# A change to a kernel

A Trainium2 kernel in raw Bass. Each change is traced through the code before it is run; then its result is given, and at the end why.

## The inputs

From the reference program:

~~~python
kernel_name = 'mk_vit_tower_cls_d4_tok_img1024_r4_e944b1'
~~~

The reference program's inputs, by name, type and shape:

~~~text
x: float32 [8, 256, 256, 1]
cls_tok: float32 [1, 1, 256]
L0_tok_Wa: float32 [1024, 1]
L0_tok_ba: float32 [1]
L0_tok_Wd1: float32 [3072, 3]
L0_tok_bd1: float32 [3]
L0_tok_Wd2: float32 [12288, 3]
L0_tok_bd2: float32 [3]
L0_tok_Wd3: float32 [49152, 3]
L0_tok_bd3: float32 [3]
L0_attn_Wk: float32 [64, 256]
L0_attn_Wv: float32 [64, 256]
L0_attn_Wq: float32 [64, 256]
L0_attn_Wg: float32 [1, 256]
L0_attn_bg: float32 [1]
L0_attn_Wo: float32 [256, 64]
L0_ffn_norm_scale: float32 [256]
L0_ffn_w_router: float32 [8, 256]
L0_ffn_w_up: float32 [8, 1024, 256]
L0_ffn_w_down: float32 [8, 256, 512]
L1_attn_Wq_down: float32 [256, 1024]
L1_attn_Wk_down: float32 [256, 1024]
L1_attn_Wv_down: float32 [256, 1024]
L1_attn_Wq_up_c: float32 [64, 8]
L1_attn_Wq_up_e: float32 [64, 8]
L1_attn_Wk_up_c: float32 [64, 8]
L1_attn_Wk_up_e: float32 [64, 8]
L1_attn_Wv_up: float32 [64, 16]
L1_attn_Wc: float32 [256, 256]
L1_ffn_w_router: float32 [16, 256]
L1_ffn_gate_up_proj: float32 [16, 256, 1024]
L1_ffn_down_proj: float32 [16, 512, 256]
L1_ffn_w_gate: float32 [512, 256]
L1_ffn_w_up: float32 [512, 256]
L1_ffn_w_down: float32 [256, 512]
L2_attn_Win_f: float32 [1024, 256]
L2_attn_convw_f: float32 [512, 4]
L2_attn_convb_f: float32 [512]
L2_attn_Wx_f: float32 [80, 512]
L2_attn_Wdt_f: float32 [512, 16]
L2_attn_bdt_f: float32 [512]
L2_attn_Alog_f: float32 [512, 32]
L2_attn_Dp_f: float32 [512]
L2_attn_Wout_f: float32 [256, 512]
L2_attn_ln_g_f: float32 [256]
L2_attn_ln_b_f: float32 [256]
L2_attn_Win_b: float32 [1024, 256]
L2_attn_convw_b: float32 [512, 4]
L2_attn_convb_b: float32 [512]
L2_attn_Wx_b: float32 [80, 512]
L2_attn_Wdt_b: float32 [512, 16]
L2_attn_bdt_b: float32 [512]
L2_attn_Alog_b: float32 [512, 32]
L2_attn_Dp_b: float32 [512]
L2_attn_Wout_b: float32 [256, 512]
L2_attn_ln_g_b: float32 [256]
L2_attn_ln_b_b: float32 [256]
L2_attn_Wfuse: float32 [256, 512]
L2_attn_bfuse: float32 [256]
L2_ffn_gate_w: float32 [8, 256]
L2_ffn_down_w: float32 [8, 64, 256]
L2_ffn_down_b: float32 [8, 64]
L2_ffn_up_w: float32 [8, 256, 64]
L2_ffn_up_b: float32 [8, 256]
L3_attn_W_Q: float32 [256, 256]
L3_attn_W_K: float32 [256, 256]
L3_attn_W_V: float32 [256, 256]
L3_attn_W_K_prime: float32 [256, 256]
L3_attn_W_O: float32 [256, 256]
L3_attn_alpha: float32 []
L3_ffn_router_w: float32 [32, 256]
L3_ffn_router_b: float32 [32]
L3_ffn_weights1: float32 [32, 256, 64]
L3_ffn_bias1: float32 [32, 64]
L3_ffn_weights2: float32 [32, 64, 256]
L3_ffn_bias2: float32 [32, 256]
~~~

## The kernel

This version passes the check below. Parts that the changes do not touch are left out, as marked.

~~~python
from contextlib import ExitStack
import numpy as np
import concourse.bass as bass
from concourse import mybir
F32 = mybir.dt.float32
BF16 = mybir.dt.bfloat16
U32 = mybir.dt.uint32
ALU = mybir.AluOpType
ACT = mybir.ActivationFunctionType
AX = mybir.AxisListType.X
P = 128
B = 8
D = 256
C = D // P
IMG = 256
T = IMG + 1
TP = 3 * P
BANK = 512
# ... lines 19 to 24 left out
def signal(nc, ctx, name):
    return ctx.enter_context(nc.semaphore(name))
class Link:
    def __init__(self, eng, sem):
        self.eng, self.sem, self.i, self.per, self.k, self.done = eng, sem, None, 0, 0, 0
    def __call__(self, ins):
        ins.then_inc(self.sem, 1)
        self.k += 1
        at = self.done + self.k
        self.eng.wait_ge(self.sem, at if self.i is None else self.i * self.per + at)
    def enter(self, i, per):
        self.done, self.k, self.i, self.per = self.done + self.k, 0, i, per
    def leave(self, rounds):
        assert self.k == self.per, (self.k, self.per)
# ... lines 39 to 50 stand in the diff
    with nc.Block() as block:
        @block.sync
        def _(sp):
            sp.dma_start(k.cls[:], cls_tok).then_inc(k.loads, 16)
            sp.wait_ge(k.loads, 16)
        @block.vector
        def _(dve):
            nc.vector.memset(k.ones[:], 1.0)
            nc.vector.memset(k.mean[:], 1.0 / D)
            nc.vector.memset(k.eps[:, 0:1], 1e-5)
            nc.vector.memset(k.eps[:, 1:2], 1e-6)
            nc.vector.memset(k.xb[:], 0.0)
            nc.vector.memset(k.ident[:], 0.0).then_inc(k.const_set, 1)
        @block.gpsimd
        def _(pool):
            pool.wait_ge(k.const_set, 1)
            nc.gpsimd.affine_select(out=k.ident[:], in_=k.ident[:], compare_op=ALU.not_equal, fill=1.0,
                                    base=0, pattern=[[-1, P]], channel_multiplier=1).then_inc(k.const_set, 1)
            pool.wait_ge(k.const_set, 2)
def section_tokens(nc, k, img, wa, wd, tok_b):
    rows = [IMG >> l for l in range(4)]
# ... lines 72 to 77 stand in the diff
        lo = sb("lo", [P, BB, cols[1], rows[0]])
# ... lines 79 to 91 left out
        sums = ctx.enter_context(nc.psum_tensor("tok_sums", [P, BANK], F32))
        back = nc.dram_tensor("tok_back", [B, D, IMG], F32).ap()
# ... lines 94 to 100 stand in the diff
                sp.dma_start(pix[:], img).then_inc(img_in, 16)
                for g in range(4):
                    for l in (1, 2, 3):
                        sp.dma_start(w[l][G * g:G * g + G], wd[l]).then_inc(w_in, 16)
                    sp.dma_start(wca[G * g:G * g + G], wa).then_inc(w_in, 16)
                sp.dma_start(bias[:], tok_b.partition_broadcast(P)).then_inc(w_in, 16)
                for bb in range(BB):
                    sp.wait_ge(rec_done, bb + 1)
                    sp.dma_start(back_out[bb], pix[:, bb].rearrange("p r n -> p (r n)")).then_inc(out_done, 16)
                sp.wait_ge(out_done, 16 * BB)
                for c in range(C):
                    sp.dma_start(k.h[:, c, :, 1:T], back_in[c]).then_inc(tok_in, 16)
                sp.wait_ge(tok_in, 16 * C)
            @block.tensor
            def _(pe):
                pe.wait_ge(dots, 1)
                nc.tensor.matmul(sums[:, 0:20], group[:], part[:], start=True, stop=True).then_inc(summed, 1)
            @block.scalar
            def _(act):
                act.wait_ge(logits, 1)
                nc.scalar.activation(ex[:], lg[:], ACT.Exp).then_inc(exped, 1)
            @block.vector
            def _(dve):
# ... lines 124 to 150 left out
                for j, l in enumerate((3, 2, 1)):
                    n = 3 * cols[l] * rows[l]
                    for bb in range(BB):
                        for s in range(3):
                            at = j * 6 + bb * 3 + s
# ... lines 156 to 181 left out
                for bb in range(BB):
                    nc.vector.tensor_scalar_mul(low[3][:, bb], low[3][:, bb], ex[:, 18 + bb:19 + bb])
                    for j, l in enumerate((3, 2, 1)):
                        for s in range(3):
                            at = j * 6 + bb * 3 + s
                            last = nc.vector.tensor_scalar_mul(det[l][:, bb, s], det[l][:, bb, s], ex[:, at:at + 1])
                link(last)
                for l in (3, 2, 1):
# ... lines 190 to 199 left out
                    for bb in range(BB):
                        L, Hh = lo[:, bb, 0:R, 0:2 * N], hi[:, bb, 0:R, 0:2 * N]
                        nc.vector.tensor_tensor(dst[:, bb, 0::2, :], L, Hh, ALU.add)
                        last = nc.vector.tensor_tensor(dst[:, bb, 1::2, :], L, Hh, ALU.subtract)
                        if l == 1:
                            last.then_inc(rec_done, 1)
# ... lines 206 to 230 stand in the diff
            if use and i >= 2:
# ... lines 232 to 234 left out
            use(B - 1)
# ... lines 236 to 267 stand in the diff
            if use:
                dve.wait_ge(k.ln_free, i + 2)
                use(i)
    return tensor, scalar, vector
def section_memory(nc, k, wqv, wk, wg, bg, wo):
    M = 64
# ... lines 274 to 279 stand in the diff
        w_qv, w_k = sb("wqv", [P, C, 2 * M]), sb("wk", [P, C, M])
        w_g, w_gd = sb("wg", [P, C]), sb("wgd", [P, C, B * B])
        w_o, nbg = sb("wo", [M, D]), sb("nbg", [P, 1])
# ... lines 283 to 289 left out
        p_s, p_r = ps("ps", [P, BANK]), ps("pr", [P, BANK])
# ... lines 291 to 303 stand in the diff
                    pool.wait_ge(s["decays"], i + 1)
                    for t in range(2):
                        part = dec[:, i % 2, t * T:t * T + P]
                        ins = nc.gpsimd.affine_select(out=part, in_=part, compare_op=ALU.is_ge, fill=0.0, base=0,
                                                      pattern=[[1, P]], channel_multiplier=-1)
                    ins.then_inc(s["masked"], 1)
            @block.tensor
            def _(pe):
# ... lines 312 to 332 left out
                def spread(i):
# ... lines 334 to 341 left out
                    nc.tensor.matmul(p_c[:, 0:T], pick[:, i, :], cum[:], start=True, stop=True).then_inc(s["spread"], 1)
# ... lines 343 to 382 left out
            def _(act):
# ... lines 384 to 419 left out
            def _(dve):
# ... lines 421 to 451 left out
                for i in range(B):
                    weigh(i)
                    if i:
                        add(i - 1)
# ... lines 456 to 462 stand in the diff
def attention_slots(A, fold):
# ... lines 464 to 466 left out
    if fold:
# ... lines 468 to 470 left out
    for u in range(-2, U + 2):
# ... lines 472 to 496 left out
        if 0 <= u + 1 < U:
            use("m", u + 1)
# ... lines 499 to 509 stand in the diff
        wq, wk = sb("wq", [P, QS, C, G * P]), sb("wk", [P, A, C, G * P])
# ... lines 511 to 527 left out
        rp = sb("rp", [P, 3, T]) if rope else None
# ... lines 529 to 531 left out
        ring = ps("ring", [P, RING, 2, BANK])
# ... lines 533 to 541 stand in the diff
        def read_out(eng, *key):
            eng.wait_ge(free[order[key] % RING], order[key] // RING + 1)
        def bank(*key):
            return ring[:, order[key] % RING]
        def released(ins, *key):
            ins.then_inc(free[order[key] % RING], 1)
# ... lines 548 to 553 left out
        with nc.Block() as block:
            @block.sync
            def _(sp):
                ld = lambda dst, src: sp.dma_start(dst, src).then_inc(s["w_in"], 16)
                if fold:
                    for j in range(3):
                        ld(fd[:, j], fold[j])
                    ld(fu[:], fold[3])
                else:
                    ld(wq[:, 0], w_q)
                    ld(wk[:, 0], w_k)
                    ld(wv[:], w_v)
                    if A == 2:
                        ld(wk[:, 1], w_k2)
                ld(wo[:], w_o)
                ld(cst[:], con["cst"][:, 0:2])
                ld(maskf[:], con["mask"])
                ld(ind[:], con["ind"])
                if rope:
# ... lines 573 to 578 stand in the diff
                    pool.wait_ge(k.ln_free, i + 2)
                    if i >= 2:
                        read_out(pool, "v", i - 2)
                    nc.gpsimd.tensor_copy(xl[:, i % 2], k.x[:, :, i, T - 1:T].broadcast_to([P, C, HEADS])).then_inc(s["xl_in"], 1)
# ... lines 583 to 613 left out
            def _(pe):
# ... lines 615 to 661 left out
                def scores(u, a, jp):
# ... lines 663 to 677 left out
                    for t in range(2):
                        for o in range(2):
                            if row:
                                j = 2 * jp + o
                                r = slice(32 * j, 32 * j + 32)
                                at, w = (t * P, (t + 1) * P) if causal else (t * 256, 256)
                                ins1 = nc.tensor.matmul(dst1[:, o, at:at + w], q[r, b1, t * P:t * P + P], kk[r, b1, a, 0:w], start=not causal, stop=not causal or t == 1)
                        for o in range(2):
                            if col:
                                j = 2 * (1 - jp) + o
                                r = slice(32 * j, 32 * j + 32)
                                at, q0 = (t * 256, t * P) if causal else (t * 256, 0)
# ... lines 690 to 716 left out
                def values(u, a):
# ... lines 718 to 879 left out
            def _(dve):
# ... lines 881 to 993 left out
                for u in range(-2, U + 2):
# ... lines 995 to 1013 left out
                    if u >= G and g == 1:
                        take_last_spread(i - 1)
# ... lines 1016 to 1030 stand in the diff
        w_in, w_x = sb("win", [P, C, 2 * DI]), sb("wx", [P, DJ, 2 * NS_ + RK])
# ... lines 1032 to 1053 left out
        py = ps("py", [P, 2, BANK])
        pm = k.ln_ps
# ... lines 1056 to 1063 stand in the diff
            return u - B * d
        def one_state(n):
            return eyeb[:, n:n + 1].broadcast_to([3 * NS_, P])
        def units(eng, body):
# ... lines 1068 to 1077 left out
        def per_unit(eng, sem, u, per):
            n = [0]
            def link(ins):
                n[0] += 1
                assert n[0] <= per
                ins.then_inc(sem, 1)
                eng.wait_ge(sem, u * per + n[0])
            return link
        with nc.Block() as block:
            @block.sync
            def _(sp):
                f, b = dirs
                first = ((w_in[:], f["win"]), (cols[:, 0], f["cols"]), (w_x[:], f["wx"]), (w_dt[2 * NS_:], f["wdt"]), (a_n[:, 0], f["alog"]),
                         (a_n[:, 1], b["alog"]), (cols[:, 1], b["cols"]), (w_out[:, 0], f["wout"]), (w_out[:, 1], b["wout"]), (w_fu[:], f["wfu"]), (lnc[:, 0, 0:2], f["ln"]),
# ... lines 1092 to 1097 stand in the diff
                for dst, src in ((w_in[:], b["win"]), (w_x[:], b["wx"]), (w_dt[2 * NS_:], b["wdt"])):
                    sp.dma_start(dst, src).then_inc(s["in_back"], 16)
                sp.wait_ge(s["f_done"], B)
                sp.dma_start(w_fu[:], b["wfu"]).then_inc(s["out_back"], 16)
            @block.gpsimd
            def _(pool):
                pool.wait_ge(k.ln_free, B + 1)
                pool.sem_inc(s["hc_done"], 4)
# ... lines 1106 to 1139 left out
                    def link(ins, w):
                        n[0] += w
                        ins.then_inc(s["soft_link"], w)
                        pool.wait_ge(s["soft_link"], u * 3 * DJ + n[0])
# ... lines 1144 to 1163 left out
                def body(u, v, d, before, after):
                    scanned, summed, c_free = Turn(u, SUB, 4), Turn(u, NCH, 2), Turn(u, NS_, 2)
# ... lines 1166 to 1216 left out
            def _(pe):
# ... lines 1218 to 1273 left out
                def variance(u):
                    pe.wait_ge(s["sqd"], u + 1)
                    for c in range(C):
                        ins = nc.tensor.matmul(pm[:, 1, 0:T], k.mean[:], k.ln_sq[:, c, :], start=(c == 0), stop=(c == C - 1))
                    ins.then_inc(s["var"], 1)
# ... lines 1279 to 1370 left out
            def _(act):
# ... lines 1372 to 1423 left out
                def square(u):
                    act.wait_ge(s["o_out"], u + 1)
                    nc.scalar.activation(k.ln_sq[:], k.ln_cen[:], ACT.Square).then_inc(s["sqd"], 1)
                def root(u):
                    act.wait_ge(s["var"], u + 1)
                    per_unit(act, s["act_tail"], u, 1)(nc.scalar.activation(k.ln_rstd[:], pm[:, 1, 0:T], ACT.Ln, bias=k.eps[:, 0:1]))
                    nc.scalar.activation(pm[:, 1, 0:T], k.ln_rstd[:], ACT.Exp, scale=-0.5).then_inc(s["std"], 1)
# ... lines 1431 to 1451 left out
                def body(u, v, d, before, after):
                    for n in range(NCH):
# ... lines 1454 to 1463 left out
                        for m in range(4):
                            free = Turn(u, SUB, 4)(4 * (n - 1) + m + 1) if n or before is not None else None
# ... lines 1466 to 1527 left out
            def _(dve):
# ... lines 1529 to 1553 left out
                def scale(u):
# ... lines 1555 to 1602 left out
                out_chunk(last, 1, 1, DJ - 1)
# ... lines 1604 to 1613 stand in the diff
        wg, wd, wu = sb("wg", [P, C, E]), sb("wd", [P, C, E * BN]), sb("wu", [P, HC, D])
        bd, bu = sb("bd", [P, HC]), sb("bu", [P, C, E])
        iota = sb("iota", [P, E])
# ... lines 1617 to 1624 left out
        hid = sb("hid", [P, 2, HC, T])
# ... lines 1626 to 1638 stand in the diff
                    if i:
                        pe.wait_ge(s["h_act"], 2 * i + half - 1)
# ... lines 1641 to 1644 left out
                    ins.then_inc(s["h_done"], 1)
                def up(i):
                    pe.wait_ge(s["h_scaled"], i + 1)
# ... lines 1648 to 1662 left out
                nc.tensor.matmul(pl[:, 0:B * E], k.ones[0:B, 0:P], diag[:].rearrange("p b e -> p (b e)"), start=True, stop=True).then_inc(s["spread"], 1)
# ... lines 1664 to 1669 left out
            def _(act):
                ln_scalar(act)
                act.wait_ge(s["sm_in"], 1)
                nc.scalar.activation(ex[:], lg[:], ACT.Exp).then_inc(s["sm_out"], 1)
                act.wait_ge(s["w_in"], 16 * 6)
                for i in range(B):
                    for j in range(HC):
                        if j % 2 == 0:
                            act.wait_ge(s["h_done"], 2 * i + j // 2 + 1)
                        if i >= 2 and j == 0:
                            act.wait_ge(s["y_done"], i - 1)
                        ins = nc.scalar.activation(hid[:, i % 2, j, :], ph[:, j // 2, j % 2, 0:T], ACT.Gelu, bias=bd[:, j:j + 1])
                        if j % 2:
                            ins.then_inc(s["h_act"], 1)
            @block.vector
            def _(dve):
# ... lines 1686 to 1690 left out
                def scale(i):
                    dve.wait_ge(s["h_act"], 2 * i + 2)
                    g = gcol[:, i, :].unsqueeze(2).broadcast_to([P, HC, T])
                    nc.vector.tensor_tensor(hid[:, i % 2], hid[:, i % 2], g, ALU.mult).then_inc(s["h_scaled"], 1)
# ... lines 1695 to 1701 left out
                nc.vector.tensor_scalar_mul(pool_[:], pool_[:], 1.0 / T).then_inc(s["pooled"], 1)
                dve.wait_ge(s["logits"], 1)
                link(nc.vector.tensor_reduce(st[:, 0:1], pl[0:B, 0:E], AX, ALU.max))
                nc.vector.tensor_scalar(lg[:], pl[0:B, 0:E], st[:, 0:1], None, ALU.subtract).then_inc(s["sm_in"], 1)
# ... lines 1706 to 1721 left out
                nc.vector.tensor_tensor(diag[:], wt[:].unsqueeze(1).broadcast_to([B, B, E]), k.ident[0:B, 0:B].unsqueeze(2).broadcast_to([B, B, E]), ALU.mult).then_inc(s["diag_set"], 1)
# ... lines 1723 to 1728 left out
                for c in range(C):
                    ins = nc.vector.tensor_tensor(bprod[:, c], gates, bu[:, c, :].unsqueeze(1).broadcast_to([P, B, E]), ALU.mult)
                link(ins)
                link(nc.vector.tensor_reduce(bias[:], bprod[:], AX, ALU.add))
                for i in range(B):
                    scale(i)
# ... lines 1735 to 1741 stand in the diff
    return min(P, NTOK - m * P)
NTOK = B * T
# ... lines 1744 to 1750 stand in the diff
    NBLK = (K * NTOK + E * (P - 1)) // P
    HID = 512
    J = HID // P
# ... lines 1754 to 1759 stand in the diff
        w_r, rb, sc = sb("wr", [P, C, E]), sb("rb", [P, E]), sb("sc", [P, C])
        iota = sb("iota", [P, 48])
        iorev, k128 = sb("iorev", [P, E]), sb("k128", [P, NCK])
        tri_f, tri = sb("trif", [P, P]), sb("tri", [P, P], BF16)
        oneb = sb("oneb", [P, P], BF16)
        zero, valid = sb("zero", [P, D]), sb("valid", [P, NCK])
# ... lines 1766 to 1776 left out
        rw = sb("rw", [P, C, E + P])
        tok = sb("tok", [P, NCK, 2 * E + D])
        rstd = sb("rstd", [P, 2, 1 + rms, T])
        if rms:
            xn, eps2 = sb("xn", [P, 2, C, T]), sb("eps2", [P, 1])
# ... lines 1782 to 1790 left out
        pu = ps("pu", [P, 2, 2, BANK])
# ... lines 1792 to 1795 left out
# ... lines 1796 to 1809 stand in the diff
        xf, hf = flat(k.x[:]), flat(k.h[:])
        per_chunk = lambda ap: ap.unsqueeze(2).broadcast_to([P, NCK, E])
        per_expert = lambda ap: ap.unsqueeze(1).broadcast_to([P, NCK, E])
# ... lines 1813 to 1820 left out
        with nc.Block() as block:
            @block.sync
            def _(sp):
                sp.dma_start(w_r[:], w_router).then_inc(s["r_in"], 16)
                sp.dma_start(iota[:], k.iota.partition_broadcast(P)).then_inc(s["r_in"], 16)
                sp.dma_start(tri_f[:], k.tri).then_inc(s["r_in"], 16)
                if rms:
                    sp.dma_start(sc[:], scale).then_inc(s["r_in"], 16)
                if top == "one":
                    sp.dma_start(rb[:], b_router.partition_broadcast(P)).then_inc(s["r_in"], 16)
                if shared:
                    sp.dma_start(up[:, WR - 1], w_up[E]).then_inc(s["s_in"], 16)
# ... lines 1833 to 1838 stand in the diff
                        sp.wait_ge(s["y_ps"], b - WR + 1)
                    if shared and b == WR - 1:
                        sp.wait_ge(s["sh_out"], B)
                    e = sp.value_load(eb[0:1, b:b + 1], min_val=0, max_val=E - 1)
                    if glu:
                        sp.dma_start(up[:, v], w_up[bass.ds(e, 1)].rearrange("o p c f -> p (o c) f")).then_inc(wsem[v], 16)
                        sp.dma_start(down[:, v], w_down[bass.ds(e, 1)].rearrange("o p c f -> p (o c) f")).then_inc(wsem[v], 16)
                    else:
                        sp.dma_start(wt[:, v], w_up[bass.ds(e, 1)].rearrange("o p f -> p (o f)")).then_inc(wsem[v], 16)
# ... lines 1848 to 1852 left out
                ahead = WR - 1
# ... lines 1854 to 1862 left out
            def _(pool):
                if rms:
                    for i in range(B):
                        pool.wait_ge(s["xn_set"], i + 1)
                        nc.gpsimd.tensor_tensor(k.h[:, :, i, :], k.h[:, :, i, :], xn[:, i % 2], ALU.add).then_inc(s["skipped"], 1)
                pool.wait_ge(s["zeroed"], 16)
                pool.wait_ge(s["routed"], 1)
                for m in range(NCK):
                    w = chunk_width(m)
                    pool.wait_ge(s["tok_set"], m + 1)
                    for j in range(K):
                        nc.gpsimd.indirect_dma_start(x_dram, bass.IndirectOffsetOnAxis(ap=slot[0:w, j, m:m + 1], axis=0), tok[0:w, m, rows], None).then_inc(scattered, 16)
                for v in range(YR):
                    pool.wait_ge(ysem[v], 16 * len(range(v, NBLK, YR)))
                for m in range(NCK):
                    w = chunk_width(m)
                    if m >= GR:
                        pool.wait_ge(s["mixed"], m - GR + 1)
                    for j in range(K):
                        nc.gpsimd.indirect_dma_start(yg[0:w, m % GR, j, :], None, y_dram, bass.IndirectOffsetOnAxis(ap=slot[0:w, j, m:m + 1], axis=0)).then_inc(gsem[m % GR], 16)
            @block.tensor
            def _(pe):
                def mean(i):
# ... lines 1886 to 1892 stand in the diff
                    if i >= 2:
                        pe.wait_ge(s["log"], i - 1)
                    for c in range(C):
                        ins = nc.tensor.matmul(pu[:, i % 2, 1, 0:T], k.mean[:], sq[i % 2][:, c, :], start=(c == 0), stop=(c == C - 1))
                    ins.then_inc(s["var"], 1)
                def turn_and_route(i):
                    if i == 0:
                        pe.wait_ge(s["rw_set"], 1)
                    for m in chunks_of[i]:
                        w = chunk_width(m)
                        at = slice(m * P, m * P + w)
# ... lines 1904 to 2009 left out
                for m in range(NCK):
# ... lines 2011 to 2017 left out
                    if m >= 2:
                        pe.wait_ge(s["combined"], m - 1)
# ... lines 2020 to 2025 stand in the diff
                def square(i):
# ... lines 2027 to 2042 stand in the diff
                        act.wait_ge(s["turned"], m + 1)
                        nc.scalar.copy(tok[0:w, m, :], pl[0:w, m % 2, 0:2 * E + D]).then_inc(s["tok_out"], 1)
                square(0)
# ... lines 2046 to 2087 left out
                def take_result(b):
# ... lines 2089 to 2091 left out
                    nc.scalar.activation(yo[:, b % YR, :], pl[:, 1, 0:D], ACT.Copy if glu else ACT.Relu).then_inc(s["y_in"], 1)
                    act.wait_ge(s["y_in"], b + 1)
                    act.dma_start(y_dram[b * P:b * P + P], yo[:, b % YR, :]).then_inc(ysem[b % YR], 16)
                if glu:
                    take_rows(0)
                for b in range(NBLK + 1):
                    if b < NBLK:
                        activate(b)
                    if glu and b + 1 < NBLK:
# ... lines 2101 to 2106 stand in the diff
                nc.vector.memset(zero[:], 0.0).then_inc(s["zero_set"], 1)
                nc.vector.memset(keep[:], 1.0)
                nc.vector.memset(oneb[:], 1.0)
                nc.vector.memset(valid[:], 1.0)
                link(nc.vector.memset(lg[:, NCK - 1, :], 0.0))
                nc.vector.memset(keep[:, :, 0:1], 0.0)
# ... lines 2113 to 2118 stand in the diff
                link(nc.vector.tensor_scalar(k128[:], iota[:, 0:NCK], float(P), None, ALU.mult))
                link(nc.vector.memset(valid[0:chunk_width(NCK - 1), NCK - 1:NCK], 1.0))
                if rms:
                    nc.vector.memset(eps2[:], 1e-11)
                for c, (at, eye) in enumerate(((0, E), (P, 0))):
# ... lines 2124 to 2149 stand in the diff
                wl = chunk_width(NCK - 1)
                for part in ((slice(0, P), slice(0, NCK - 1)), (slice(0, wl), slice(NCK - 1, NCK))):
# ... lines 2152 to 2243 left out
                for m in range(NCK):
# ... lines 2245 to 2254 left out
                        dve.wait_ge(s["mixed"], m + 1)
# ... lines 2256 to 2273 stand in the diff
        k.cls = sb("cls", [P, C])
        k.ones = sb("ones", [P, TP])
        k.mean = sb("mean", [P, P])
        k.ident = sb("ident", [P, P])
# ... lines 2278 to 2280 left out
        k.ln_ps = ctx.enter_context(nc.psum_tensor("ln_ps", [P, 2, BANK], F32))
        k.iota, k.tri, k.ctx = a["iota"], a["tri"], ctx
        section_constants(nc, k, a["cls"])
        section_tokens(nc, k, a["img"], a["wa"], [None, a["wd3"], a["wd2"], a["wd1"]], a["tok_b"])
# ... lines 2285 to 2300 stand in the diff
            section_attention(nc, k, "duo", False, 1.0 / DH ** 0.5, con, a["duo_q"], a["duo_k"], a["duo_v"], a["duo_o"],
                              w_k2=a["duo_k2"], alpha=a["duo_alpha"])
        if last >= 8:
            section_sparse(nc, k, "sw", 32, "one", a["sw_wr"], a["sw_w"], None, b_router=a["sw_br"])
        with nc.Block() as block:
            @block.sync
# ... lines 2307 to 2312 stand in the diff
def kmajors(w):
    E, K, M = w.shape
    return np.ascontiguousarray(w.reshape(E, K // P, P, M).transpose(0, 2, 1, 3))
def pad_rows(w):
    M = w.shape[1]
# ... lines 2318 to 2423 left out
~~~

## The check

Each version is built for the chip and then run in the instruction-level simulator with its race detector on. The run must end, and the outputs must be finite and agree with the reference within bounds. A version can fail by a data race, a semaphore race, a deadlock, NaN or inf, wrong values, a read of memory that it has not written, or a refusal by the build. The simulator fills memory that was never written with NaN and refuses most reads of bytes that still belong to an earlier tile.

## Change 1, to the kernel above

~~~diff
--- before.py
+++ after.py
@@ -39,12 +39,18 @@
         self.done, self.k, self.i = self.done + rounds * self.per, 0, None
 def settle(eng, k):
     eng.sem_inc(k.passed, 1)
-def clear(nc, k, sems):
-    with nc.Block() as block:
-        @block.vector
-        def _(dve):
-            for sem in [*sems, *k.shared]:
-                dve.sem_clear(sem)
+SHARED = ("dve_link", "act_link", "pool_link", "ln_free", "ln_mean", "ln_var", "ln_sqd", "ln_cent", "ln_std", "ln_log", "ffn_out")
+def open_section(nc, k, name):
+    k.sems = ExitStack()
+    k.dve_link, k.act_link, k.pool_link, k.ln_free, k.ln_mean, k.ln_var, k.ln_sqd, k.ln_cent, k.ln_std, k.ln_log, k.ffn_out = k.shared = [
+        signal(nc, k.sems, name + "_" + n) for n in SHARED]
+def close_section(k, sems):
+    if k.old is not None:
+        k.old.close()
+    k.old, k.stale = k.sems, [*sems, *k.shared]
+def clear_stale(eng, k):
+    for sem in k.stale:
+        eng.sem_clear(sem)
 class Kit:
     pass
 def section_constants(nc, k, cls_tok):
@@ -72,6 +78,7 @@
     cols = [8 >> l for l in range(4)]
     BB = 2
     G = 32
+    open_section(nc, k, "tokens")
     with ExitStack() as ctx:
         sb = lambda name, shape: ctx.enter_context(nc.sbuf_tensor("tok_" + name, shape, F32))
         pix = sb("pix", [P, BB, cols[0], rows[0]])
@@ -94,7 +101,7 @@
         back_out = back.rearrange("(s b) (q r) n -> s (b q) (r n)", s=BB, r=cols[0])
         back_in = back.rearrange("b (c f) n -> c f b n", c=C)
         sigs = img_in, w_in, dots, summed, logits, exped, rec_done, out_done, tok_in = tuple(
-            signal(nc, ctx, "tok_" + n) for n in ("img_in", "w_in", "dots", "summed", "logits", "exped", "rec_done", "out_done", "tok_in"))
+            signal(nc, k.sems, "tok_" + n) for n in ("img_in", "w_in", "dots", "summed", "logits", "exped", "rec_done", "out_done", "tok_in"))
         with nc.Block() as block:
             @block.sync
             def _(sp):
@@ -206,25 +213,25 @@
                     if l > 1:
                         link(last)
                         link(nc.vector.tensor_scalar_mul(dst[:], dst[:], 0.5))
-        clear(nc, k, sigs)
-def layer_norm(nc, k, block, after=None):
+        close_section(k, sigs)
+def layer_norm(nc, k, block, first=0):
     sq, rstd, ps = [k.ln_sq, k.ln_cen], k.ln_rstd, k.ln_ps
     def tensor(pe, use=None):
         def mean(i):
-            if i:
-                pe.wait_ge(k.ln_cent, i)
+            if i > first:
+                pe.wait_ge(k.ln_cent, i - first)
             for c in range(C):
                 ins = nc.tensor.matmul(ps[:, 0, 0:T], k.mean[:], k.h[:, c, i:i + 1, :], start=(c == 0), stop=(c == C - 1))
             ins.then_inc(k.ln_mean, 1)
         def variance(i):
-            pe.wait_ge(k.ln_sqd, i + 1)
-            if i:
-                pe.wait_ge(k.ln_log, i)
+            pe.wait_ge(k.ln_sqd, i - first + 1)
+            if i > first:
+                pe.wait_ge(k.ln_log, i - first)
             for c in range(C):
                 ins = nc.tensor.matmul(ps[:, 1, 0:T], k.mean[:], sq[i % 2][:, c, :], start=(c == 0), stop=(c == C - 1))
             ins.then_inc(k.ln_var, 1)
-        mean(0)
-        for i in range(B):
+        mean(first)
+        for i in range(first, B):
             if i + 1 < B:
                 mean(i + 1)
             variance(i)
@@ -236,32 +243,32 @@
     def scalar(act):
         act.preload_act_table_set("natural_log_exp_and_others")
         def square(i):
-            act.wait_ge(k.ln_cent, i + 1)
-            if i >= 2:
-                act.wait_ge(k.ln_var, i - 1)
+            act.wait_ge(k.ln_cent, i - first + 1)
+            if i - first >= 2:
+                act.wait_ge(k.ln_var, i - first - 1)
             nc.scalar.activation(sq[i % 2][:], k.x[:, :, i, :], ACT.Square).then_inc(k.ln_sqd, 1)
         def root(i):
-            act.wait_ge(k.ln_var, i + 1)
-            if i:
+            act.wait_ge(k.ln_var, i - first + 1)
+            if i > first:
                 act.wait_ge(k.ln_free, i + 1)
             nc.scalar.activation(rstd[:], ps[:, 1, 0:T], ACT.Ln, bias=k.eps[:, 0:1]).then_inc(k.ln_log, 1)
-            act.wait_ge(k.ln_log, i + 1)
+            act.wait_ge(k.ln_log, i - first + 1)
             nc.scalar.activation(rstd[:], rstd[:], ACT.Exp, scale=-0.5).then_inc(k.ln_std, 1)
-        square(0)
-        for i in range(B):
+        square(first)
+        for i in range(first, B):
             if i + 1 < B:
                 square(i + 1)
             root(i)
     def vector(dve, use=None):
         def center(i):
-            dve.wait_ge(k.ln_mean, i + 1)
+            dve.wait_ge(k.ln_mean, i - first + 1)
             nc.vector.tensor_tensor(k.x[:, :, i, :], k.h[:, :, i, :], ps[:, 0, 0:T].unsqueeze(1).broadcast_to([P, C, T]), ALU.subtract).then_inc(k.ln_cent, 1)
         def normalize(i):
-            dve.wait_ge(k.ln_std, i + 1)
+            dve.wait_ge(k.ln_std, i - first + 1)
             nc.vector.tensor_tensor(k.x[:, :, i, :], k.x[:, :, i, :], rstd[:].unsqueeze(1).broadcast_to([P, C, T]), ALU.mult).then_inc(k.ln_free, 1)
-        dve.sem_inc(k.ln_free, 1)
-        center(0)
-        for i in range(B):
+        dve.sem_inc(k.ln_free, 1 + first)
+        center(first)
+        for i in range(first, B):
             if i + 1 < B:
                 center(i + 1)
             normalize(i)
@@ -274,6 +281,7 @@
     SC = 1.0 / (M ** 0.5) / (T ** 0.5)
     T1 = T - P
     S3 = T + T1
+    open_section(nc, k, "memory")
     with ExitStack() as ctx:
         sb = lambda name, shape: ctx.enter_context(nc.sbuf_tensor("mem_" + name, shape, F32))
         ps = lambda name, shape: ctx.enter_context(nc.psum_tensor("mem_" + name, shape, F32))
@@ -291,13 +299,14 @@
         p_o, p_z = k.ln_ps, p_r
         names = ("w_in w_ready z_done exp_gate gate_one log_gate cum_set turned ccol_set qv_done qv_out keys_done keys_out spread cols decays masked "
                  "scored weighed readed reads_out out_done outed").split()
-        s = {n: signal(nc, ctx, "mem_" + n) for n in names}
+        s = {n: signal(nc, k.sems, "mem_" + n) for n in names}
         ln_tensor, ln_scalar, ln_vector = layer_norm(nc, k, None)
         with nc.Block() as block:
             @block.sync
             def _(sp):
                 for dst, src in ((w_g[:], wg), (nbg[:], bg.partition_broadcast(P)), (w_qv[:], wqv), (w_k[:], wk), (w_o[:], wo)):
                     sp.dma_start(dst, src).then_inc(s["w_in"], 16)
+                clear_stale(sp, k)
             @block.gpsimd
             def _(pool):
                 for i in range(B):
@@ -456,7 +465,7 @@
                     if i + 1 < B:
                         columns(i + 1)
                 add(B - 1)
-        clear(nc, k, s.values())
+        close_section(k, s.values())
 HEADS, DH, G, J4 = 16, 16, 4, 4
 U = B * G
 RING, NB, NE = 3, 6, 4
@@ -499,11 +508,12 @@
             if A == 2:
                 use("lk", u + 1)
     return n
-def section_attention(nc, k, tag, causal, scale, con, w_q, w_k, w_v, w_o, fold=None, rope=None, w_k2=None, alpha=None):
+def section_attention(nc, k, tag, causal, scale, con, w_q, w_k, w_v, w_o, fold=None, rope=None, w_k2=None, alpha=None, normed=0):
     A = 2 if w_k2 is not None else 1
     QS = 2 if rope else 1
     MR = 24 if rope else 16
     SW = 384 if causal else 512
+    open_section(nc, k, tag)
     with ExitStack() as ctx:
         sb = lambda name, shape, dt=F32: ctx.enter_context(nc.sbuf_tensor(tag + "_" + name, shape, dt))
         ps = lambda name, shape: ctx.enter_context(nc.psum_tensor(tag + "_" + name, shape, F32))
@@ -533,9 +543,9 @@
         po = k.ln_ps
         NEGI, SEL = 0, 1
         names = "w_in done built xl_in vl_in kb_in mp_in log_in av_done os_in og_in nlq_in pn_in".split()
-        s = {n: signal(nc, ctx, tag + "_" + n) for n in names}
-        free = [signal(nc, ctx, tag + "_free%d" % n) for n in range(RING)]
-        ln_tensor, ln_scalar, ln_vector = layer_norm(nc, k, None)
+        s = {n: signal(nc, k.sems, tag + "_" + n) for n in names}
+        free = [signal(nc, k.sems, tag + "_free%d" % n) for n in range(RING)]
+        ln_tensor, ln_scalar, ln_vector = layer_norm(nc, k, None, normed)
         order = attention_slots(A, fold)
         def done(eng, *key):
             eng.wait_ge(s["done"], order[key] + 1)
@@ -573,6 +583,7 @@
                     ld(rp[:], rope)
                 if alpha is not None:
                     ld(al[:, 0:1], alpha.partition_broadcast(P))
+                clear_stale(sp, k)
             @block.gpsimd
             def _(pool):
                 def last_token(i):
@@ -1016,15 +1027,16 @@
                         add(i - 1)
                     if 0 <= u + 1 < U:
                         lower_query(u + 1)
-        clear(nc, k, [*s.values(), *free])
+        close_section(k, [*s.values(), *free])
 DI, NS_, RK, KC = 512, 32, 16, 4
 DJ = DI // P
 NQ_ = 8
 QN = NS_ // NQ_
 TU = T + KC - 1
-def section_mamba(nc, k, con, dirs, bfuse):
+def section_mamba(nc, k, con, dirs, bfuse, normed=0):
     UN = 2 * B
     L = T - 1
+    open_section(nc, k, "mamba")
     with ExitStack() as ctx:
         sb = lambda name, shape, dt=F32: ctx.enter_context(nc.sbuf_tensor("ssm_" + name, shape, dt))
         ps = lambda name, shape: ctx.enter_context(nc.psum_tensor("ssm_" + name, shape, F32))
@@ -1056,8 +1068,8 @@
         names = ("w_first w_in w_ready eye_set rates in_back out_back x_in proj_done proj_free lead uc_done xd_done xd_out part_set part_cut stacked last_bc last_out rate_l decay_l sum_l y_last z_last dt_done "
                  "dt_free dt_exp dt_set c_done c_free b_done b_free da_done b_set hc_done y_free ys_done o_done o_out "
                  "sqd var std scaled normed f_done f_out conv_link soft_link soft_low soft_top last_link act_head act_tail").split()
-        s = {n: signal(nc, ctx, "ssm_" + n) for n in names}
-        ln_tensor, ln_scalar, ln_vector = layer_norm(nc, k, None)
+        s = {n: signal(nc, k.sems, "ssm_" + n) for n in names}
+        ln_tensor, ln_scalar, ln_vector = layer_norm(nc, k, None, normed)
         NCH = DJ * QN
         SUB = 4 * NCH
         def image(u, d):
@@ -1092,6 +1104,7 @@
                          (lnc[:, 1, 0:2], b["ln"]), (lnc[:, 0, 2], bfuse), (eye3[:], con["sel"]))
                 for n, (dst, src) in enumerate(first):
                     sp.dma_start(dst, src).then_inc(s["w_first" if n < 2 else "w_in"], 16)
+                clear_stale(sp, k)
                 sp.wait_ge(s["proj_done"], 8 * B)
                 sp.wait_ge(s["xd_done"], B)
                 sp.wait_ge(s["dt_done"], DJ * B)
@@ -1604,10 +1617,11 @@
                 out_last(last)
                 scale(last)
                 add(last, 1)
-        clear(nc, k, s.values())
+        close_section(k, s.values())
 def section_adapters(nc, k, w_g, w_d, b_d, w_u, b_u):
     E, BN = 8, 64
     HC = E * BN // P
+    open_section(nc, k, "adapters")
     with ExitStack() as ctx:
         sb = lambda name, shape, dt=F32: ctx.enter_context(nc.sbuf_tensor("ada_" + name, shape, dt))
         ps = lambda name, shape: ctx.enter_context(nc.psum_tensor("ada_" + name, shape, F32))
@@ -1626,13 +1640,14 @@
         pl = ps("pl", [P, BANK])
         ph = ps("ph", [P, 2, 2, BANK])
         py = k.ln_ps
-        s = {n: signal(nc, ctx, "ada_" + n) for n in "w_in pooled logits sm_in sm_out diag_set spread gates_set h_done h_act h_scaled y_done y_out".split()}
+        s = {n: signal(nc, k.sems, "ada_" + n) for n in "w_in pooled logits sm_in sm_out diag_set spread gates_set h_done h_act h_scaled y_done y_out".split()}
         ln_tensor, ln_scalar, ln_vector = layer_norm(nc, k, None)
         with nc.Block() as block:
             @block.sync
             def _(sp):
                 for dst, src in ((wg[:], w_g), (wd[:], w_d), (wu[:], w_u), (bd[:], b_d), (bu[:], b_u), (iota[:], k.iota[0:E].partition_broadcast(P))):
                     sp.dma_start(dst, src).then_inc(s["w_in"], 16)
+                clear_stale(sp, k)
             @block.tensor
             def _(pe):
                 def down(i, half):
@@ -1735,7 +1750,7 @@
                     if i:
                         add(i - 1)
                 add(B - 1)
-        clear(nc, k, s.values())
+        close_section(k, s.values())
 NTOK = B * T
 NCK = -(-NTOK // P)
 def chunk_width(m):
@@ -1744,7 +1759,7 @@
 NCK = -(-NTOK // P)
 def chunk_width(m):
     return min(P, NTOK - m * P)
-def section_sparse(nc, k, tag, E, top, w_router, w_up, w_down, b_router=None, scale=None, shared=False):
+def section_sparse(nc, k, tag, E, top, w_router, w_up, w_down, b_router=None, scale=None, shared=False, ahead=0):
     K = 2 if top == "softmax2" else 1
     rms = top == "softmax2"
     glu = top != "one"
@@ -1754,6 +1769,7 @@
     WR, XR, YR, GR = (3, 4, 3, 4) if glu else (6, 6, 4, 4)
     XB = 1 if glu else 2
     EH = E // 2 if E > 16 else E
+    open_section(nc, k, tag)
     with ExitStack() as ctx:
         sb = lambda name, shape, dt=F32: ctx.enter_context(nc.sbuf_tensor(tag + "_" + name, shape, dt))
         ps = lambda name, shape: ctx.enter_context(nc.psum_tensor(tag + "_" + name, shape, F32))
@@ -1796,14 +1812,15 @@
         names = ("r_in s_in zero_set zeroed rw_set mean cent sqd var log std free xn_set skipped turned tok_out hot_in ranked gate_in exp_in gate_set "
                  "tok_set routed xt_ps xt_in up_done g_act hid_in ht_ps ht_in y_ps y_in mixed ym_ps combined "
                  "sh_up sh_act sh_hid sh_out sh_add").split()
-        s = {n: signal(nc, ctx, tag + "_" + n) for n in names}
-        wsem = [signal(nc, ctx, tag + "_w_in%d" % v) for v in range(WR)]
-        xsem = [signal(nc, ctx, tag + "_x_in%d" % v) for v in range(XR)]
-        ysem = [signal(nc, ctx, tag + "_y_out%d" % v) for v in range(YR)]
+        s = {n: signal(nc, k.sems, tag + "_" + n) for n in names}
+        wsem = [signal(nc, k.sems, tag + "_w_in%d" % v) for v in range(WR)]
+        xsem = [signal(nc, k.sems, tag + "_x_in%d" % v) for v in range(XR)]
+        ysem = [signal(nc, k.sems, tag + "_y_out%d" % v) for v in range(YR)]
         scattered = signal(nc, k.ctx, tag + "_scattered")
         gsem = [signal(nc, k.ctx, tag + "_g_in%d" % v) for v in range(GR)]
         sq = [k.ln_sq, k.ln_cen]
         rows = slice(E, E + D)
+        ends = {((i + 1) * T - 1) // P: i for i in range(ahead)}
         chunks_of = [[m for m in range(NCK) if (m * P + chunk_width(m) - 1) // T == i] for i in range(B)]
         n_r = 3 + (1 if rms else 0) + (1 if top == "one" else 0)
         flat = lambda ap: ap.rearrange("p c b t -> p c (b t)")
@@ -1833,6 +1850,7 @@
                     sp.dma_start(down[:, WR - 1], w_down[E]).then_inc(s["s_in"], 16)
                 sp.wait_ge(s["zero_set"], 1)
                 sp.dma_start(x_dram.rearrange("(r p) d -> p r d", p=P), zero[:].unsqueeze(1).broadcast_to([P, NBLK, D])).then_inc(s["zeroed"], 16)
+                clear_stale(sp, k)
                 def load_weights(b):
                     v = b % WR
                     if b >= WR:
@@ -1886,7 +1904,7 @@
                     if i >= 2:
                         pe.wait_ge(s["cent"], i - 1)
                     for c in range(C):
-                        ins = nc.tensor.matmul(pu[:, i % 2, 0, 0:T], k.mean[:], k.h[:, c, i, :], start=(c == 0), stop=(c == C - 1))
+                        ins = nc.tensor.matmul(pu[:, i % 2, 0, 0:T], k.mean[:], k.h[:, c, i % B, :], start=(c == 0), stop=(c == C - 1))
                     ins.then_inc(s["mean"], 1)
                 def variance(i):
                     pe.wait_ge(s["sqd"], i + 1)
@@ -2020,6 +2038,11 @@
                     for c in range(C):
                         ins = nc.tensor.transpose(pl[:, m % 2, c * P:c * P + w], src[:, c * P:c * P + P], k.ident[0:w, 0:w])
                     ins.then_inc(s["ym_ps"] if K == 2 else s["mixed"], 1)
+                    if m - 1 in ends:
+                        pe.wait_ge(s["combined"], m)
+                        mean(B + ends[m - 1])
+                    if m - 3 in ends:
+                        variance(B + ends[m - 3])
             @block.scalar
             def _(act):
                 act.preload_act_table_set("natural_log_exp_and_others")
@@ -2027,16 +2050,17 @@
                     act.wait_ge(s["cent"], i + 1)
                     if i >= 2:
                         act.wait_ge(s["var"], i - 1)
-                    nc.scalar.activation(sq[i % 2][:], k.x[:, :, i, :], ACT.Square).then_inc(s["sqd"], 1)
+                    nc.scalar.activation(sq[i % 2][:], k.x[:, :, i % B, :], ACT.Square).then_inc(s["sqd"], 1)
                 def root(i):
                     act.wait_ge(s["var"], i + 1)
                     if i >= 2:
                         act.wait_ge(s["free"], i - 1)
-                    if rms:
+                    if rms and i < B:
                         nc.scalar.activation(rstd[:, i % 2, 1], pu[:, i % 2, 1, 0:T], ACT.Ln, bias=eps2[:, 0:1], scale=1.0 + 1e-6)
                     nc.scalar.activation(rstd[:, i % 2, 0], pu[:, i % 2, 1, 0:T], ACT.Ln, bias=k.eps[:, 0:1]).then_inc(s["log"], 1)
                     act.wait_ge(s["log"], i + 1)
-                    nc.scalar.activation(rstd[:, i % 2], rstd[:, i % 2], ACT.Exp, scale=-0.5).then_inc(s["std"], 1)
+                    r = rstd[:, i % 2] if i < B else rstd[:, i % 2, 0]
+                    nc.scalar.activation(r, r, ACT.Exp, scale=-0.5).then_inc(s["std"], 1)
                 def take_tokens(i):
                     for m in chunks_of[i]:
                         w = chunk_width(m)
@@ -2101,6 +2125,13 @@
                         take_rows(b + 1)
                     if b:
                         take_result(b - 1)
+                if ahead:
+                    act.preload_act_table_set("natural_log_exp_and_others")
+                for i in range(ahead + 1):
+                    if i < ahead:
+                        square(B + i)
+                    if i:
+                        root(B + i - 1)
             @block.vector
             def _(dve):
                 link = Link(dve, k.dve_link)
@@ -2113,6 +2144,25 @@
                 nc.vector.memset(valid[:, NCK - 1:NCK], 0.0)
                 if not glu:
                     nc.vector.memset(ht[64:65, :, :], 1.0)
+                def center(i):
+                    dve.wait_ge(s["mean"], i + 1)
+                    nc.vector.tensor_tensor(k.x[:, :, i % B, :], k.h[:, :, i % B, :], pu[:, i % 2, 0, 0:T].unsqueeze(1).broadcast_to([P, C, T]), ALU.subtract).then_inc(s["cent"], 1)
+                def normalize(i):
+                    dve.wait_ge(s["std"], i + 1)
+                    xb = k.x[:, :, i % B, :]
+                    by = lambda g: rstd[:, i % 2, g].unsqueeze(1).broadcast_to([P, C, T])
+                    if rms and i < B:
+                        if i >= 2:
+                            dve.wait_ge(s["skipped"], i - 1)
+                        nc.vector.tensor_tensor(xn[:, i % 2], xb, by(0), ALU.mult).then_inc(s["xn_set"], 1)
+                        dve.wait_ge(s["xn_set"], i + 1)
+                        for c in range(C):
+                            ins = nc.vector.scalar_tensor_tensor(out=xb[:, c], in0=xb[:, c], scalar=sc[:, c:c + 1], in1=rstd[:, i % 2, 1], op0=ALU.mult, op1=ALU.mult)
+                    else:
+                        ins = nc.vector.tensor_tensor(xb, xb, by(0), ALU.mult)
+                    ins.then_inc(s["free"], 1)
+                center(0)
+                center(1)
                 dve.wait_ge(s["r_in"], 16 * n_r)
                 nc.vector.tensor_copy(tri[:], tri_f[:])
                 nc.vector.tensor_scalar(iorev[:], iota[:, 0:E], -1.0, float(E), ALU.mult, ALU.add)
@@ -2124,26 +2174,8 @@
                     nc.vector.tensor_copy(rw[:, c, at:at + E], w_r[:, c, :])
                     ins = nc.vector.tensor_copy(rw[:, c, eye:eye + P], k.ident[:])
                 ins.then_inc(s["rw_set"], 1)
-                def center(i):
-                    dve.wait_ge(s["mean"], i + 1)
-                    nc.vector.tensor_tensor(k.x[:, :, i, :], k.h[:, :, i, :], pu[:, i % 2, 0, 0:T].unsqueeze(1).broadcast_to([P, C, T]), ALU.subtract).then_inc(s["cent"], 1)
-                def normalize(i):
-                    dve.wait_ge(s["std"], i + 1)
-                    xb = k.x[:, :, i, :]
-                    by = lambda g: rstd[:, i % 2, g].unsqueeze(1).broadcast_to([P, C, T])
-                    if rms:
-                        if i >= 2:
-                            dve.wait_ge(s["skipped"], i - 1)
-                        nc.vector.tensor_tensor(xn[:, i % 2], xb, by(0), ALU.mult).then_inc(s["xn_set"], 1)
-                        dve.wait_ge(s["xn_set"], i + 1)
-                        for c in range(C):
-                            ins = nc.vector.scalar_tensor_tensor(out=xb[:, c], in0=xb[:, c], scalar=sc[:, c:c + 1], in1=rstd[:, i % 2, 1], op0=ALU.mult, op1=ALU.mult)
-                    else:
-                        ins = nc.vector.tensor_tensor(xb, xb, by(0), ALU.mult)
-                    ins.then_inc(s["free"], 1)
-                center(0)
                 for i in range(B):
-                    if i + 1 < B:
+                    if 0 < i < B - 1:
                         center(i + 1)
                     normalize(i)
                 dve.wait_ge(s["tok_out"], NCK)
@@ -2256,18 +2288,20 @@
                     src = pl[:, m % 2, 0:C * P].rearrange("p (c t) -> p c t", c=C)[:, :, 0:w]
                     dst = hf[:, :, m * P:m * P + w]
                     nc.vector.tensor_tensor(dst, dst, src, ALU.add).then_inc(s["combined"], 1)
+                    if m - 1 in ends:
+                        center(B + ends[m - 1])
+                    if m - 4 in ends:
+                        normalize(B + ends[m - 4])
                 dve.wait_ge(s["combined"], NCK)
-        clear(nc, k, [*s.values(), *wsem, *xsem, *ysem])
+                if ahead:
+                    dve.wait_ge(s["free"], B + ahead)
+        close_section(k, [*s.values(), *wsem, *xsem, *ysem])
 def build(nc, a, out, last):
     with ExitStack() as ctx:
         sb = lambda name, shape, dt=F32: ctx.enter_context(nc.sbuf_tensor(name, shape, dt))
         k = Kit()
-        (k.const_set, k.loads, k.dve_link, k.act_link, k.pool_link, k.ln_free, k.ln_mean, k.ln_var, k.ln_sqd, k.ln_cent,
-         k.ln_std, k.ffn_out, k.stored, k.passed) = [signal(nc, ctx, name) for name in (
-             "const_set", "loads", "dve_link", "act_link", "pool_link", "ln_free", "ln_mean", "ln_var", "ln_sqd", "ln_cent",
-             "ln_std", "ffn_out", "stored", "passed")]
-        k.ln_log = signal(nc, ctx, "ln_log")
-        k.shared = [k.dve_link, k.act_link, k.pool_link, k.ln_free, k.ln_mean, k.ln_var, k.ln_sqd, k.ln_cent, k.ln_std, k.ln_log, k.ffn_out]
+        k.const_set, k.loads, k.stored, k.passed = [signal(nc, ctx, name) for name in ("const_set", "loads", "stored", "passed")]
+        k.old, k.stale = None, []
         k.h = sb("h", [P, C, B, T])
         k.x = sb("x", [P, C, B, T])
         k.xb = sb("xb", [P, C, TP])
@@ -2285,16 +2319,16 @@
         if last >= 1:
             section_memory(nc, k, a["mem_wqv"], a["mem_wk"], a["mem_wg"], a["mem_bg"], a["mem_wo"])
         if last >= 2:
-            section_sparse(nc, k, "moe0", 8, "softmax2", a["moe0_r"], a["moe0_up"], a["moe0_down"], scale=a["moe0_scale"])
+            section_sparse(nc, k, "moe0", 8, "softmax2", a["moe0_r"], a["moe0_up"], a["moe0_down"], scale=a["moe0_scale"], ahead=B - 2)
         con = {"cst": a["cst"], "ind": a["ind"], "mask": a["mask"]}
         if last >= 3:
             section_attention(nc, k, "lat", True, 1.0 / DH ** 0.5, con, None, None, None, a["lat_o"],
-                              fold=(a["lat_qd"], a["lat_kd"], a["lat_vd"], a["lat_up"]), rope=a["rope"])
+                              fold=(a["lat_qd"], a["lat_kd"], a["lat_vd"], a["lat_up"]), rope=a["rope"], normed=B - 2)
         if last >= 4:
-            section_sparse(nc, k, "moe1", 16, "sigmoid1", a["moe1_r"], a["moe1_up"], a["moe1_down"], shared=True)
+            section_sparse(nc, k, "moe1", 16, "sigmoid1", a["moe1_r"], a["moe1_up"], a["moe1_down"], shared=True, ahead=B - 2)
         if last >= 5:
             section_mamba(nc, k, {"sel": a["sel"]}, [{n: a["ssm_%s_%s" % (n, d)] for n in ("win", "wx", "wdt", "wout", "wfu", "cols", "alog", "ln")} for d in "fb"],
-                          a["ssm_bfuse"])
+                          a["ssm_bfuse"], normed=B - 2)
         if last >= 6:
             section_adapters(nc, k, a["ada_wg"], a["ada_wd"], a["ada_bd"], a["ada_wu"], a["ada_bu"])
         if last >= 7:
@@ -2307,6 +2341,10 @@
             def _(sp):
                 sp.dma_start(out, k.h[:]).then_inc(k.stored, 16)
                 sp.wait_ge(k.stored, 16)
+            @block.vector
+            def _(dve):
+                clear_stale(dve, k)
+        k.old.close()
 def kmajor(w):
     K, M = w.shape
     return np.ascontiguousarray(w.reshape(K // P, P, M).transpose(1, 0, 2))
~~~

### Trace

1. The hunks, in order.
- `clear` is replaced by `open_section` (11 fresh `SHARED` semaphores per section), `close_section` (frees the previous section's stack) and `clear_stale`.
- Tokens, memory, attention, mamba, adapters and sparse allocate from `k.sems`. All but tokens call `clear_stale(sp, k)` after their first DMAs.
- `layer_norm` gains `first`, which shifts the counts on `ln_cent`, `ln_sqd`, `ln_log`, `ln_var`, `ln_mean` and `ln_std`. `ln_free` starts at `1 + first`.
- Sparse gains `ahead` and `ends`. `mean`, `variance`, `square`, `root`, `center` and `normalize` run again for `B + i` on `pu`, `sq`, `rstd`, `k.x` and `k.h`.
- On DVE, `center(0)` and `center(1)` move ahead of the `r_in` wait.
- `build` passes `ahead = normed = 6` and adds a final clear.

2. Semaphore lifetime. Section N allocates while N-1's stack is still open. It clears N-1's semaphores in its own block and then closes that stack. Can a freed semaphore come back non-zero? N+1 can only receive N-1's numbers, and those were cleared in N's block. `section_memory` clears the token set, and the last block clears the `sw` set before `k.old.close()`.

Is the SP clear ordered with the waits of the previous block? The old `clear` also ran in a later `nc.Block()` with no explicit wait, and every section hands `k.h` over at a block boundary, so both depend on the join at block end. The `Block` implementation is not printed. Section N never names a stale semaphore, since `k.shared` is rebound to new objects in `open_section` while `k.stale` keeps the old ones. DMA semaphores such as `w_in`, `wsem` and `ysem` are waited to full count inside their own block (for example `pool.wait_ge(ysem[v], ...)`).

3. Semaphore count, against 256 per core.
- Persistent: 4, plus `scattered` and `gsem` at 5 per sparse section, so at most 19.
- Sparse glu: 41 names + 10 + 11 = 62.
- Attention: 13 + 3 + 11 = 27.
- Mamba: about 52 + 11 = 63.
- Adapters: 13 + 11 = 24.
- `sw`: 41 + 16 + 11 = 68.

The worst pair is moe1 with mamba: 62 + 63 + 14 = 139. How many semaphores the builder reserves is not printed. The stacks are also freed out of LIFO order, and the allocator is not printed either. On the printed numbers the total fits.

4. `layer_norm` with `first = 6`. `ln_free` starts at 7.
- `mean(6)` has no wait. `mean(7)` waits `ln_cent >= 1`.
- `variance(6)` waits `sqd >= 1`. `variance(7)` waits `sqd >= 2` and `log >= 1`.
- `square(7)` writes `sq[1]`, which has no earlier reader in this block.
- `root(7)` waits `ln_free >= 8`, the value after `normalize(6)`, which protects `rstd`.
- `normalize(7)` brings `ln_free` to 9 = B + 1, matching `pool.wait_ge(k.ln_free, B + 1)`.

Pool's `last_token` for images 0 to 5 waits `i + 2 <= 7`, which passes at once; that data comes from the previous block. Are `use` callbacks lost for images below 6? The loop now starts at `first`, so a `use` passed to `vector` by attention or mamba would skip images 0 to 5. Those call sites are left out.

5. `ends`. With T = 257 the last token of image i is 256, 513, 770, 1027, 1284, 1541, giving chunks 2, 4, 6, 8, 10, 12. NCK = 17, so m runs 0 to 16.
- PE: `mean(8+j)` at m = 3+2j and `variance(8+j)` at m = 5+2j, the last at 15.
- DVE: `center(8+j)` at m = 3+2j and `normalize(8+j)` at m = 6+2j, the last at 16.

All six images fall inside the loop.

6. Deadlock in the tail?
- PE at m = 3 waits `combined >= 3`, meaning chunks 0 to 2. DVE's adds for those need only transposes already issued. `cent >= 7` is long met.
- DVE at m = 3 runs add 3, then `center(8)` on `mean >= 9`.
- ACT runs `square(8)` on `cent >= 9`, then `square(9)` on `cent >= 10` and `var >= 8`.
- PE at m = 5 waits `combined >= 4` and `>= 5`, runs `mean(9)` (`cent >= 8`), then `variance(8)` (`sqd >= 9`, `log >= 7`).
- DVE runs `center(9)` at m = 5. ACT then reaches `root(8)`, and `normalize(8)` at m = 6 gets `std >= 9`. Of `combined`, PE's transpose 6 needs only `>= 5`.
- At m = 7, `mean(10)` needs `combined >= 7`, which is add 6, issued before `normalize(8)`. `variance(9)` needs `sqd >= 10` and `log >= 8`.
- ACT's order continues `square(10)`, `root(9)`. `center(10)` comes at m = 7 and `normalize(9)` at m = 8.
- At the end, `root(13)` needs `var >= 14` (m = 15) and `free >= 12` (`normalize(11)`, m = 12).

The final wait `free >= 14` equals 8 + 6. No cycle appears.

7. Data hazards in the tail.
- `k.h` read by `mean` and `center`: `combined >= m` covers image j's last chunk m-1. `center` is behind `mean` through `s["mean"]`. Add m writes columns from 128m, which lie past image j: 384 > 256 for j = 0.
- `pu` bank (i%2, 0): `mean(i)` waits `cent >= i-1`, which is `center(i-2)`.
- `pu` bank (i%2, 1): `variance(i)` waits `log >= i-1`. `center` on DVE and `root` on ACT use different banks.
- `rstd`: `root(i)` waits `free >= i-1`. For `i >= B` only plane 0 is written and read.
- `sq`: `square(i)` waits `var >= i-1`.

Does `mean(8)` overwrite `pu` while the expert phase still reads it? It waits on `combined`. The gathers behind `combined` wait for every `ysem`, hence for every `take_result`, which ACT issues after its `activate` calls. The DVE readers of `pu` precede the adds on the same queue.

Are `k.x`, `k.ln_sq` or `k.ln_cen` reused as scratch in the combine loop? `xf` exists, but lines 2011 to 2017 and 2245 to 2254 are left out. In the K = 1 branch the transposes increment `mixed` and read `src`, which is not shown.

8. Values. `center` and `normalize` for `i >= B` use `k.mean`, `k.eps[:, 0:1]` and `scale=-0.5`, the same arithmetic as `layer_norm`. `rms and i < B` keeps `xn`, `xn_set` and `skipped` at their old counts. The Pool add into `k.h` is issued before the scatter on its queue. For moe1, the shared-expert add (`sh_add`) is left out.

9. Reordered DVE head. `center(1)` waits `mean >= 2`. `mean(1)` has no wait (`i >= 2` only). If PE issued `turn_and_route(0)`, which waits `rw_set`, before `mean(1)`, a cycle would form. In the old order `center(1)` already preceded `normalize(0)`, whose output the turn needs, so `mean(1)` had to precede it. The loop `0 < i < B - 1` issues centers 2 to 7, eight in all. `zero_set` is still incremented first, so SP reaches its clear. `normalize` reads `sc` after the `r_in` wait.

10. Weighing. No printed line produces a deadlock, a miscount or an unordered access. The riskiest new access is `mean(B + j)`, which reads `k.h` and writes `pu` in the middle of the combine loop. It is closed by `pe.wait_ge(s["combined"], m)` and `pe.wait_ge(s["cent"], i - 1)`. The open points lie in omitted code: semaphore supply and free order, the ordering of the SP clear, and `use` callbacks or `k.x` scratch. The forecast is a pass.

Verdict before the run: it passes the check (chance of passing: 62 in 100).

### Result

The version failed with a data race.

~~~text
RaceCondition: Single-core race (core 0)
READ(moe0_eps2) without proper synchronization with prior op WRITE(moe0_eps2) which is DVE instruction #234, but this READ is only synchronized with DVE instructions through #229.
Prior Instruction I-3923 : DVE Memset wait:S[moe0_dve_link]>=3 out=[dt.float32@moe0_eps2_set:[[1, 128], [1, 1]]] mode=Const constant=758115327 
Current Instruction I-3318 : ACT Activation wait:S[moe0_var]>=1 out=[dt.float32@moe0_rstd_set+257:[[1028, 128], [1, 257]]] in=[dt.float32@moe0_pu_set+512:[[2048, 128], [1, 257]], dt.float32@moe0_eps2_set:[[1, 128], [1, 1]], 1.000001, 0] func=ActivationFunctionType.Ln 
~~~

## Trying a fix

The current instruction is ACT's `Ln` in `root(0)` of `moe0`, which reads `eps2` after `moe0_var >= 1`. The prior write is DVE #234, `nc.vector.memset(eps2[:], 1e-11)`. ACT's only chain to DVE runs through `cent`, `sqd` and `var`, so it knows DVE through #229. Counting back from #234 over `valid`, `k128`, `iorev` and `tri` makes #229 `center(1)`. Before the change, `center(0)` followed the memset, and `cent` published it. The added `center(0)` and `center(1)` before the `r_in` wait removed that cover. The memset can precede `center(0)` again; it needs no loaded data, so the opening memsets suit it and the early centers stay. The other writes passed over have `rw_set` or, likely, later DVE signals.

~~~diff
--- before.py
+++ after.py
@@ -2137,4 +2137,6 @@
                 link = Link(dve, k.dve_link)
                 nc.vector.memset(zero[:], 0.0).then_inc(s["zero_set"], 1)
+                if rms:
+                    nc.vector.memset(eps2[:], 1e-11)
                 nc.vector.memset(keep[:], 1.0)
                 nc.vector.memset(oneb[:], 1.0)
@@ -2169,6 +2171,4 @@
                 link(nc.vector.tensor_scalar(k128[:], iota[:, 0:NCK], float(P), None, ALU.mult))
                 link(nc.vector.memset(valid[0:chunk_width(NCK - 1), NCK - 1:NCK], 1.0))
-                if rms:
-                    nc.vector.memset(eps2[:], 1e-11)
                 for c, (at, eye) in enumerate(((0, E), (P, 0))):
                     nc.vector.tensor_copy(rw[:, c, at:at + E], w_r[:, c, :])
~~~

With the memset among the opening ones, the increment of `cent` by `center(0)` comes after it, and `square(0)`, `variance(0)` and `root(0)` carry that order to ACT. No semaphore count, wait or allocation changes, and `eps2` has no other printed writer. The remaining risk is a fault that this race hid: the tail normalisation, the clears, or left-out `use` callers with `normed=6`. A pass is more likely than not. Chance of passing: 73 in 100.

The patched version passed the check.

The run confirms the cure: the patched version passed, though it was not run on a chip. No wait is added, and the early `center` calls stay, so nothing of the change is given up. "ACT's only chain to DVE" rests partly on left-out `scalar` lines and is likely rather than shown, as is the remark on the other writes passed over. Their order and the left-out `use` callers are settled only as far as the check reaches.

## Why change 1 failed

The rule comes from the Trainium skill, "Trainium Architecture — The Big Picture": engines run in parallel and synchronize only through semaphores. Before the change, program order on DVE put the memset ahead of the increment of `cent`; `root(0)` has no wait of its own on it.

A chip is exposed too (not run): in the failing version the memset sits behind a wait on four DMAs, and if they land late, `root(0)` takes stale SBUF bytes as the `Ln` bias.

The trace in hindsight. Step 9 visited the moved `center(0)` and `center(1)` but tested only for a cycle, the number of centers, the place of the `zero_set` increment and one operand: "`normalize` reads `sc` after the `r_in` wait." It never listed the DVE writes that the two calls jumped over, nor their readers on other engines, though the printed lines show both ends for `eps2`. Step 10's "No printed line produces a deadlock, a miscount or an unordered access" is therefore false.

Step 3 miscounted: sparse has 40 names, not 41 (61 for glu, 67 for `sw`), and mamba has 53 (64 in all). The moe1 and mamba sum stays 139. Step 2's "N+1 can only receive N-1's numbers" is too narrow: moe0 takes 61 while the token section freed 20, so it must take other numbers; this did not cause the failure. The trace named no fault; the code behind its open points stands unchanged in the patched version, which passed.

To carry over. When an instruction that increments a semaphore moves earlier on its engine in raw Bass, list every read and write that it now precedes, constant memsets included. For each, find the conflicting accesses on other engines and in DMAs, and the wait that still orders each of them.
